# A change to a kernel

A Trainium2 kernel in raw Bass. Each change is traced through the code before it is run; then its result is given, and at the end why.

## The inputs

From the reference program:

~~~python
kernel_name = 'mk_xattn_ffn_d1_seqx_r4_b6be1d'
~~~

The reference program's inputs, by name, type and shape:

~~~text
x: float32 [8, 512, 256]
ctx_1024: float32 [8, 64, 256]
L0_xattn_Wq: float32 [256, 16, 64]
L0_xattn_bq: float32 [16, 64]
L0_xattn_Wk: float32 [256, 16, 64]
L0_xattn_bk: float32 [16, 64]
L0_xattn_Wv: float32 [256, 16, 64]
L0_xattn_bv: float32 [16, 64]
L0_xattn_Wo: float32 [16, 64, 256]
L0_xattn_bo: float32 [256]
L0_ffn_wq: float32 [256, 256]
L0_ffn_wk: float32 [256, 256]
L0_ffn_wv: float32 [256, 256]
L0_ffn_wo: float32 [256, 256]
L0_ffn_w1: float32 [256, 1024]
L0_ffn_w2: float32 [1024, 256]
L0_ffn_w3: float32 [256, 1024]
L0_ffn_attn_norm_w: float32 [256]
L0_ffn_ff_norm_w: float32 [256]
L0_ffn_moe_norm_w: float32 [256]
L0_ffn_router_w: float32 [256, 8]
L0_ffn_ew1: float32 [8, 256, 256]
L0_ffn_ew2: float32 [8, 256, 256]
L0_ffn_ew3: float32 [8, 256, 256]
~~~

## The kernel

This version passes the check below. Parts that the changes do not touch are left out, as marked.

~~~python
from contextlib import ExitStack
import concourse.bass as bass
from concourse import mybir
ALU = mybir.AluOpType
ACT = mybir.ActivationFunctionType
AX = mybir.AxisListType
F32 = mybir.dt.float32
F32R = mybir.dt.float32r
BF16 = mybir.dt.bfloat16
P = 128
B, S, D = 8, 512, 256
T = S // P
KD = D // P
CH, CHD, CK = 16, 64, 64
PAIRS = CH // 2
H, HD = 16, 16
NREP = 6
KREP = NREP * HD
MROWS = 3
G = H // 4
FF = 1024
FB = FF // P
E, EH = 8, 256
EB = EH // P
EPS = 1e-5
REG = S * B + P
XW = D + 4
MT = 2 * S * B // P + E
EW = (2 * KD + EB) * D
MASKED = -1e30
PBUF = 4
EW_EARLY = 6
Q_PART = (0, 0, 1, 1, 0, 2)
K_PART = (0, 1, 0, 1, 2, 0)
UNITS = 10
CHUNKS = 3
SHIFTS = ((0, 8), (8, 16))
PER = dict(
# ... lines 39 to 43 left out
    q_out=96, k_out=96, rep_q=96, rep_k=96, z=1,
# ... lines 45 to 50 left out
AHEAD = dict(fd_n=1, fd_ps=1, y=1, y_out=16)
def scores_of(grp):
    order = [("sc", grp, u) for u in range(6)] + [("va", grp, 0)]
    order += [("sc", grp, u) for u in range(6, 9)] + [("va", grp, 1), ("sc", grp, 9)]
    return order
SCORES = []
# ... lines 57 to 63 left out
CROSS = [
# ... lines 65 to 71 left out
ON_PE = ("x_turn", "m", "bqk", "cs", "vw", "ct", "cv")
def interleaved():
    first, last = CROSS.index(("bqk", 0)), CROSS.index(("ct", 3, 1))
    slots = [i for i, s in enumerate(CROSS) if s[0] in ON_PE and first <= i <= last]
    order, given = [], 0
    for i, s in enumerate(CROSS):
        order.append(s)
        if i in slots:
            want = (slots.index(i) + 1) * len(SCORES) // len(slots)
            order += SCORES[given:want]
            given = want
    return order
STEPS = interleaved() + [
# ... lines 85 to 98 left out
OF_PREVIOUS = ("sc", "va", "out_t")
def of_previous(step):
    return step[0][0] == "f" or step[0] in OF_PREVIOUS or step == ("shift", 1)
def steps_of(attention, net, ahead=True):
    if attention:
        first = [] if net else [("x_stats",), ("x_apply",)]
        return first + [s for s in STEPS if (net or not of_previous(s)) and (ahead or s[0][:2] != "nx")]
    return [("shift", 1), ("f_hb",)] + SCORES + [("out_t", G - 1), ("f_o_turn",), ("f_wo",), ("f_wo_sq",), ("f_o_norm",), ("f_h_turn",), ("f_yb",)]
def ending():
    order = []
    for m in range(FB + 1):
        if m < FB:
            order += [("fu", m, 0), ("fu", m, 1), ("gate", m), ("mix", m), ("fg", m, 0), ("fg", m, 1)]
        if m:
            order += [("fd", m - 1, 0), ("fd", m - 1, 1), ("mix_sq", m - 1), ("mix_y", m - 1)]
    return order + [("f_end",), ("f_scale",)]
def up_banks(b, m):
    return ((0, 1) if b is None else (2, 3)) if m % 2 and (b is None or m < 3) else (4, 5)
def rep_at(h):
    return h % (H // KD) * KD + h // (H // KD)
def score_rows(u):
    if u < 4:
        return [(u, 0, 0)]
    if u < 8:
        return [(u - 4, 1, 0), (u - 4, 3, 384)]
    return [(2 * (u - 8), 2, 0), (2 * (u - 8) + 1, 2, 256)]
def prob_at(j, kb):
    return (j * 512, 2048 + j * 512, 4096 + j * 256, 2048 + j * 512 + 384)[kb]
def xattn_ffn(nc, A, out):
    per = PER
    counted = {}
    with ExitStack() as ctx:
        def sb(name, shape, dt=F32):
            return ctx.enter_context(nc.sbuf_tensor(name, shape, dt))
        def sem(name):
            return ctx.enter_context(nc.semaphore(name))
        freed = sem("freed")
        sems = {n: sem(n) for n in per}
        kv_out = [sem(f"p0_kv_out{i}") for i in range(4)]
        p0 = {n: sem("p0_" + n) for n in ("w_first", "bias_ps", "w_early", "w_mid", "w_late", "norms", "split_hi", "split", "ident", "const", "iota", "tr_ps", "tr_sb", "kv_ps", "kv_sb", "bk")}
        moe = {n: sem("moe_" + n) for n in ("table_step", "table", "ids_off", "ids", "ew_in", "zero", "xT_ps", "xT", "up_ps", "th", "u", "g", "gT_ps", "gT", "dn_ps", "eo")}
        xs_in = [sem(f"xs_in{i}") for i in range(4)]
        eo_out = [sem(f"eo_out{i}") for i in range(4)]
# ... lines 142 to 146 left out
        wo = sb("wo", [P, KD, D])
        w1 = sb("w1", [P, 2, KD, FF], F32R)
        w3 = sb("w3", [P, 2, KD, FF], F32R)
        w2 = sb("w2", [P, FB, D])
        bq = sb("bq", [P, PAIRS])
        bk = sb("bk", [P, PAIRS])
        bv = sb("bv", [P, PAIRS])
# ... lines 154 to 157 left out
        ident = sb("ident", [P, P])
# ... lines 159 to 175 left out
        with nc.sbuf_tensor("hT", [P, 2, KD, S], F32R) as hT:
            pass
        room = sb("room", [P, 28672])
        def part(a, n):
            return room[:, a:a + n]
        wo_c = part(5120, PAIRS * D).rearrange("p (a n) -> p a n", a=PAIRS)
        wqT = part(7168, PAIRS * D).rearrange("p (a n) -> p a n", a=PAIRS)
        k_bd = part(9216, PAIRS * P).rearrange("p (a n) -> p a n", a=PAIRS)
        v_bd = part(10240, PAIRS * P).rearrange("p (a n) -> p a n", a=PAIRS)
# ... lines 185 to 197 left out
        oT = part(4096, 1024).rearrange("p (k n) -> p k n", k=KD)
        xh = part(4096, 1024).rearrange("p (t d) -> p t d", t=T)
        wq_c = part(11264, 2048).rearrange("p (k n) -> p k n", k=KD)
        wk_c = part(13312, 2048).rearrange("p (k n) -> p k n", k=KD)
        wv_c = part(15360, 2048).rearrange("p (k n) -> p k n", k=KD)
        ctx_in = part(17408, 1024).rearrange("p (t n) -> p t n", t=4)
        ctxT = part(18432, 1024).rearrange("p (k n) -> p k n", k=KD)
        bias_in = part(19456 + 3 * 512, P)[0:3 * PAIRS, :]
        kv_st = part(19456, 2048).rearrange("p (i n) -> p i n", i=4)
        w13_in = [part(15360 + i * KD * FF, KD * FF).rearrange("p (k n) -> p k n", k=KD) for i in range(2)]
        ew = part(5120, E * EW)
        base2 = 5120 + E * EW + 16
        xs = part(base2 - 16, 4 * XW).rearrange("p (i n) -> p i n", i=4)
# ... lines 211 to 222 left out
        hb = sb("hb", [P, T, D])
        xnT = sb("xnT", [P, KD, S])
        xn2T = sb("xn2T", [P, KD, S])
        o_tok = sb("o_tok", [P, T, D])
        parts = [xnT[:, :, :].rearrange("p k n -> p (k n)").bitcast(BF16).rearrange("p (a n) -> p a n", a=4),
                 part(13312, 1024).bitcast(BF16).rearrange("p (a n) -> p a n", a=4),
                 part(14336, 1024).bitcast(BF16).rearrange("p (a n) -> p a n", a=4)]
        rest = xin[:, :, :].rearrange("p t d -> p (t d)").rearrange("p (i n) -> p i n", i=2)
# ... lines 231 to 249 left out
        ahead = sb("ahead", [P, T + 1, E])
# ... lines 251 to 266 left out
        first = sb("first", [P, E + 1])
# ... lines 268 to 280 left out
        ps = ctx.enter_context(nc.psum_tensor("ps", [P, 8 * 512], F32))
        def bank(i, n=512, at=0):
            return ps[:, i * 512 + at:i * 512 + at + n]
        def internal(name, shape, dt=F32):
            return nc.dram_tensor(name, shape, dt, kind="Internal").ap()
        kt_d = internal("kt_d", (PAIRS, P, B * CK))
        vt_d = internal("vt_d", (PAIRS, P, B * CK))
# ... lines 288 to 291 left out
        def done(ins, name, n=1):
            counted[name] = counted.get(name, 0) + n
            return ins.then_inc(sems[name], n)
        def need(eng, b, name, k):
            eng.wait_ge(sems[name], b * per[name] + k + AHEAD.get(name, 0))
        def before(eng, b, name):
            if not (isinstance(b, int) and b == 0):
                eng.wait_ge(sems[name], b * per[name] + AHEAD.get(name, 0))
        def carry_wait():
            nc.vector.memset(spare[:, :], 0.0)
        def in_batches(eng, walk, before_last=lambda: None):
            walk(0, None)
            for b in range(1, B):
                walk(b, b - 1)
            before_last()
            walk(None, B - 1)
        def walked(b, c, end=False):
            return ending() if end else steps_of(b is not None, c is not None, b != B - 1)
        def in_tiles(eng, walk, peeled=1):
            for q in range(peeled):
                walk(q, q == 0, False)
            with eng.Fori(peeled, MT // 4 - 1, 1) as q:
                walk(q, False, False)
            walk(MT // 4 - 1, False, True)
        x_v = A["x"].rearrange("b (t p) d -> b p t d", p=P)
        o_v = out.rearrange("b (t p) d -> b p t d", p=P)
        def at_batch(v, b):
            return v[b:b + 1, :, :, :].rearrange("a p t d -> p (a t) d") if isinstance(b, int) else v[bass.ds(b, 1), :, :, :].rearrange("a p t d -> p (a t) d")
        def span(b, n):
            return slice(b * n, (b + 1) * n) if isinstance(b, int) else bass.ds(b * n, n)
        block = ctx.enter_context(nc.Block())
        @block.sync
        def _(sp):
            def load_x(b):
                before(sp, b, "xb")
                before(sp, b, "xn1")
                done(sp.dma_start(xin[:, :, :], at_batch(x_v, b)), "x_in", 16)
            def load_kv(b):
                before(sp, b, "vw_ps")
                for dst, src in ((k_bd, kt_d), (v_bd, vt_d)):
                    for i in range(2):
                        half = slice(i * CHD, (i + 1) * CHD)
                        done(sp.dma_start(dst[half, :, i * CK:(i + 1) * CK],
                                          src.rearrange("a p n -> p a n")[half, :, span(b, CK)]), "kv_in", 16)
            def send_shifts(b, i):
                first_head, end_head = SHIFTS[i]
                need(sp, b, "mT_sb", i + 1)
                for r in range(MROWS):
                    done(sp.dma_start(q_rep[KREP + r:KREP + r + 1, rep_at(first_head):rep_at(end_head - 1) + 1:KD, :],
                                      mT[r * H + first_head:r * H + end_head, i, :]), f"m_row{i}", 16)
            for i, src in enumerate(("L0_xattn_bq", "L0_xattn_bk", "L0_xattn_bv")):
                sp.dma_start(bias_in[i * PAIRS:(i + 1) * PAIRS, :], A[src].rearrange("h d -> (h d)").rearrange("(a p) -> a p", p=P)).then_inc(p0["w_first"], 16)
            sp.dma_start(ctx_in, A["ctx_1024"].rearrange("b k m -> (b k) m").rearrange("(t p) m -> p t m", p=P)).then_inc(p0["w_first"], 16)
            for dst, src, name in ((wq_c, "L0_xattn_Wq", "w_first"), (wk_c, "L0_xattn_Wk", "w_early"), (wv_c, "L0_xattn_Wv", "w_early")):
                for k in range(KD):
                    sp.dma_start(dst[:, k, :], A[src].rearrange("m h d -> m (h d)")[k * P:(k + 1) * P, :]).then_inc(p0[name], 16)
            sp.dma_start(wo_c[:, :, :], A["L0_xattn_Wo"].rearrange("h d m -> (h d) m").rearrange("(a p) m -> p a m", p=P)).then_inc(p0["w_mid"], 16)
            sp.dma_start(bo_bc[:, :], A["L0_xattn_bo"].partition_broadcast(P)).then_inc(p0["w_mid"], 16)
            load_x(0)
            for i in range(2 * PAIRS):
                sp.wait_ge(p0["kv_sb"], i + 1)
                sp.dma_start((kt_d, vt_d)[i % 2][i // 2, :, :], kv_st[:, i % 4, :]).then_inc(kv_out[i % 4], 16)
            for i in range(4):
                sp.wait_ge(kv_out[i], 16 * 2 * PAIRS // 4)
            sp.wait_ge(p0["const"], 9)
            load_kv(0)
            def load_late_weights():
                for dst, src in ((wq, "L0_ffn_wq"), (wk, "L0_ffn_wk")):
                    sp.dma_start(dst[:, :, :], A[src].rearrange("(k p) n -> p k n", p=P)).then_inc(p0["w_late"], 16)
                sp.dma_start(wv[:, :, 0:D], A["L0_ffn_wv"].rearrange("(k p) n -> p k n", p=P)).then_inc(p0["w_late"], 16)
                sp.dma_start(wv[:, :, D:D + E], A["L0_ffn_router_w"].rearrange("(k p) n -> p k n", p=P)).then_inc(p0["w_late"], 16)
                for dst, src in ((wo, "L0_ffn_wo"), (w13_in[0], "L0_ffn_w1"), (w13_in[1], "L0_ffn_w3"), (w2, "L0_ffn_w2")):
                    sp.dma_start(dst[:, :, :], A[src].rearrange("(k p) n -> p k n", p=P)).then_inc(p0["w_late"], 16)
                for dst, src in ((aw_bc, "L0_ffn_attn_norm_w"), (fw_bc, "L0_ffn_ff_norm_w"), (mw_bc, "L0_ffn_moe_norm_w")):
                    sp.dma_start(dst[:, :], A[src].partition_broadcast(P)).then_inc(p0["w_late"], 16)
            def tiles(q, is_first, is_last):
                for i in range(4):
                    row = sp.value_load(table[0:1, 1, span(q * 4 + i, 1)], min_val=0, max_val=E * REG)
                    if not is_first:
                        sp.wait_ge(moe["xT_ps"], q * 4 + i - 3)
                        sp.wait_ge(moe["ids"], q * 4 + i - 3)
                        sp.sem_inc(freed, 1)
                    sp.dma_start(xs[:, i, 0:D + 1], xs_d[bass.ds(row, P), 0:D + 1]).then_inc(xs_in[i], 16)
            def load_experts(experts):
                for e in experts:
                    up = ew[:, e * EW:e * EW + 2 * KD * D].rearrange("p (k i n) -> p k i n", k=KD, i=2)
                    down = ew[:, e * EW + 2 * KD * D:(e + 1) * EW].rearrange("p (m n) -> p m n", m=EB)
                    for dst, w in ((up[:, :, 0, :], "L0_ffn_ew1"), (up[:, :, 1, :], "L0_ffn_ew3"), (down, "L0_ffn_ew2")):
                        sp.dma_start(dst, A[w][e, :, :].rearrange("(k p) n -> p k n", p=P)).then_inc(moe["ew_in"], 16)
            def experts_first():
                sp.wait_ge(moe["table"], 2)
# ... lines 383 to 387 left out
                sp.dma_start(xs_d[E * REG:, D:D + 1], pad_ids[:, E:E + 1].bitcast(F32), allow_slow_non_contiguous=True).then_inc(moe["zero"], 16)
                sp.wait_ge(sems["va_ps"], B * per["va_ps"])
                sp.wait_ge(sems["b_ps"], B * per["b_ps"])
                load_experts(range(EW_EARLY, E))
                sp.wait_ge(moe["zero"], 16 * 2 * (E + 1))
                sp.wait_ge(sems["scat"], B * per["scat"])
                tiles(0, True, False)
            def batch(b, c, end=False):
                if c is not None:
                    send_shifts(c, 1)
                if b is not None:
                    if c is None:
                        load_late_weights()
                    for a in range(4):
                        for i, name in enumerate(("part1", "part2", "part3")):
                            need(sp, b, name, a + 1)
                            done(sp.dma_start(parts_d[i, a // 2, :, a % 2, :], parts[i][:, a, :]), ("q_out", "k_out")[a // 2], 16)
                    if c is not None:
                        need(sp, c, "b_ps", per["b_ps"])
                        sp.sem_inc(freed, 1)
                    need(sp, b, "k_out", per["k_out"])
                    for j in range(NREP):
                        src = parts_d[K_PART[j], 1, :, :, :].rearrange("(h d) a n -> d h (a n)", d=HD)
                        done(sp.dma_start(k_rep[j:KREP:NREP, :, :].rearrange("d (h a) n -> d h (a n)", a=KD), src), "rep_k", 16)
                    if not (isinstance(b, int) and b == B - 1):
                        load_kv(b + 1)
                        load_x(b + 1)
                    send_shifts(b, 0)
                    if b == B - 1:
                        need(sp, b, "pv_ps", per["pv_ps"])
                        need(sp, b, "q_out", per["q_out"])
                        sp.sem_inc(freed, 1)
                        need(sp, b, "scat", per["scat"])
                        load_experts(range(EW_EARLY))
                if b is None:
                    experts_first()
                elif c is not None:
                    need(sp, c, "y", 1)
                    done(sp.dma_start(at_batch(y_d, c), hb[:, :, :]), "y_out", 16)
            in_batches(sp, batch)
            sp.wait_ge(sems["y_out"], (B - 1) * per["y_out"] + AHEAD["y_out"])
            for q in range(1, B):
                tiles(q, False, False)
# ... lines 431 to 437 left out
            def load_pair(n):
                sp.dma_start(pair[:, n % PBUF, :, :, :].rearrange("p t k d -> p t (k d)"), at_batch(pairs_v, n)).then_inc(got[n % PBUF], 16)
            def send_out(n):
                sp.wait_ge(fin["y"], n + 1)
                sp.dma_start(at_batch(o_v, n), y_home[n]).then_inc(fin["out"], 16)
# ... lines 443 to 457 left out
        def _(pool):
# ... lines 459 to 491 left out
            for n, pattern, start, by_row in ((E, [[1, E]], -E, 0), (E, [[4, E]], 0, 0), (S * B // P, [[P, S * B // P]], 0, 0), (MT, [[1, MT]], 0, 0),
                                              (E + 1, [[P, E + 1]], 2 * B * S, 1), (2 * B * T, [[2 * P, B * T], [1, 2]], 0, 2)):
                g.iota(iotas[:, at:at + n], pattern=pattern, base=start, channel_multiplier=by_row).then_inc(p0["iota"], 1)
                at += n
            pool.wait_ge(p0["w_mid"], 16 * 2)
            def carry_wait(i):
                g.tensor_tensor(spare_p[:, i:i + 1], neg_half[:, 0:1], neg_half[:, 0:1], ALU.mult)
            def batch(b, c, end=False):
                steps = {"pool_a": 0, "pool_f": 1 if end else 0}
                def rsqrt(n, dst, src, over, name, count, ve):
                    k, w = steps[count], src.shape[-1]
                    steps[count] += 1
                    done(g.tensor_tensor(ve[:, k, 0:w], src, eps[:, over, 0:w], ALU.add), count)
                    need(pool, n, count, k + 1)
                    done(g.tensor_tensor(dst, ve[:, k, 0:w], neg_half[:, 0:w], ALU.pow), name)
                def crossed(t):
                    need(pool, b, "mv2", t + 1)
                    rsqrt(b, rs2[:, t:t + 1], mv2[:, t, 1:2], 0, "rstd2", "pool_a", ve_a)
                for step in walked(b, c, end):
# ... lines 511 to 515 left out
                        done(g.tensor_tensor(rs1[:, :], ve_n[:, :], neg_half[:, :], ALU.pow), "rstd1")
                    elif step[0] == "x_turn":
                        if c is None:
                            for i in range(4):
                                pool.wait_ge(kv_out[i], 16 * 2 * PAIRS // 4)
                            pool.wait_ge(p0["bk"], 1)
                        else:
                            need(pool, c, "pT_ps", 2 * T)
                            need(pool, c, "scat", per["scat"])
                        carry_wait(2)
                        done(g.tensor_copy(bq_bc, bq[:, :].unsqueeze(2).to_broadcast([P, PAIRS, P])), "bq")
                    elif step[0] == "f_hb":
                        before(pool, c, "y_out")
                        need(pool, c, "xn2", T)
                        carry_wait(1)
                        done(g.tensor_copy(hb[:, :, :], xn[:, :, :]), "hb")
                    elif step[0] == "x_bias":
# ... lines 533 to 588 left out
                def row_ids(t, i, used):
                    g.tensor_copy(ids_off[:, i:i + 1], spare_off[:, span(t, 1)]).then_inc(moe["ids_off"], 1)
                    pool.wait_ge(moe["ids_off"], t + 1)
                    pool.wait_ge(xs_in[i], used * 16 + 16)
                    if not (isinstance(used, int) and used == 0):
                        pool.wait_ge(eo_out[i], used * 16)
                    g.tensor_tensor(ids_u[:, i:i + 1], xs[:, i, D:D + 1].bitcast(mybir.dt.uint32), ids_off[:, i:i + 1], ALU.add).then_inc(moe["ids"], 1)
# ... lines 596 to 612 left out
        def _(pe):
            mm, tr = nc.tensor.matmul, nc.tensor.transpose
            pe.wait_ge(p0["ident"], 2)
            pe.wait_ge(p0["w_first"], 16 * 6)
            tr(bank(7, 3 * PAIRS), bias_in[:, :], ident[0:3 * PAIRS, 0:3 * PAIRS]).then_inc(p0["bias_ps"], 1)
            blocks = [(ctx_in[:, t, k * P:(k + 1) * P]) for k in range(KD) for t in range(4)]
            blocks += [(wq_c[:, k, a * P:(a + 1) * P]) for k in range(KD) for a in range(PAIRS)]
            for i, src in enumerate(blocks):
                last = tr(bank(i // 4, P, i % 4 * P), src, ident[:, :])
                if i % 4 == 3:
                    last.then_inc(p0["tr_ps"], 1)
            pe.wait_ge(p0["tr_sb"], 6)
            pe.wait_ge(p0["w_early"], 16 * 4)
            pe.wait_ge(p0["bk"], 3)
            for i in range(2 * PAIRS):
                if i >= 2:
                    pe.wait_ge(p0["kv_sb"], i - 1)
                w = (wk_c, wv_c)[i % 2]
                for k in range(KD):
                    last = mm(bank(6 + i % 2), w[:, k, (i // 2) * P:(i // 2 + 1) * P], ctxT[:, k, :], start=(k == 0), stop=(k == KD - 1))
                last.then_inc(p0["kv_ps"], 1)
            pe.wait_ge(p0["w_mid"], 16 * 2)
            pe.wait_ge(p0["ident"], 10)
            pe.wait_ge(p0["const"], 9)
            pe.wait_ge(p0["iota"], 3)
            pe.wait_ge(p0["kv_sb"], 16)
            def v_at(kb, h):
                return (kb * H + h) * (HD + 1)
            def batch(b, c, end=False):
                def turn(n, src, banks, waits, name, halves=(0, 1)):
                    for t2 in halves:
                        for w, count in waits(t2):
                            need(pe, n, w, count)
                        for k in range(KD):
                            for t in (2 * t2, 2 * t2 + 1):
                                last = tr(bank(banks[t2], P, (k * 2 + t % 2) * P), src[:, t, k * P:(k + 1) * P], ident[:, :])
                        done(last, name)
                for step in walked(b, c, end):
                    kind = step[0]
                    if kind == "x_turn":
                        turn(b, xh, (0, 1), lambda t2: [("xn1", 1), (("m_act", "m_dve")[t2], 1)], "xT1")
                    elif kind == "m":
                        i = step[1]
# ... lines 656 to 714 left out
                    elif kind == "qk":
                        a = step[1]
                        if a == 0:
                            if c is None:
                                pe.wait_ge(p0["w_late"], 16 * 11)
                            need(pe, b, "xn2T", 2)
                        w = (wq, wk)[a // 2]
                        for k in range(KD):
# ... lines 723 to 736 left out
                    elif kind == "max":
                        hp, t = step[1:]
                        nmax = hp * T + t
                        if nmax == 0:
                            need(pe, b, "slot", 1)
                            need(pe, b, "rep_q", per["rep_q"])
                            need(pe, b, "rep_k", per["rep_k"])
                            if c is None:
                                pe.wait_ge(p0["split"], 2)
                            else:
                                need(pe, c, "fu_g", 2)
                        elif nmax >= 2:
                            need(pe, b, "a_max", nmax - 1)
# ... lines 750 to 814 left out
                    elif kind == "fu":
                        m, i = step[1:]
                        if m == 0:
                            need(pe, c, "hT_lo", 2)
                        elif m == 1:
                            if b is not None:
                                need(pe, b, "v_sb", T)
                        else:
# ... lines 823 to 839 left out
            in_batches(pe, batch)
            pe.wait_ge(sems["b_exp"], B * per["b_exp"])
            pe.wait_ge(moe["table"], 2)
            pe.wait_ge(moe["ew_in"], 16 * 3 * E)
            def tiles(q, is_first, is_last):
                def turn_x(t, i):
                    pe.wait_ge(xs_in[i % 4], (q + i // 4) * 16 + 16)
                    if not (is_first and i < 2):
                        pe.wait_ge(moe["xT"], t - 1)
                    for k in range(KD):
                        last = tr(bank(i % 2, P, k * P), xs[:, i % 4, k * P:(k + 1) * P], ident[:, :])
                    last.then_inc(moe["xT_ps"], 1)
                def up(t, i):
                    at = pe.value_load(table[0:1, 0, span(t, 1)], min_val=0, max_val=(E - 1) * EW)
                    pe.wait_ge(moe["xT"], t + 1)
                    if not (is_first and i < 2):
                        pe.wait_ge(moe["g"], t - 1)
                    for k in range(KD):
                        last = mm(bank(2 + i % 2), xsT[:, i % 2, k * P:(k + 1) * P], ew[:, bass.ds(at + k * 2 * D, 2 * D)], start=(k == 0), stop=(k == KD - 1))
                    last.then_inc(moe["up_ps"], 1)
                def turn_g(t, i):
                    pe.wait_ge(moe["g"], t + 1)
                    if not (is_first and i < 2):
                        pe.wait_ge(moe["gT"], t - 1)
                    for k in range(EB):
                        last = tr(bank(4 + i % 2, P, k * P), e_g[:, i % 2, k * P:(k + 1) * P], ident[:, :])
                    last.then_inc(moe["gT_ps"], 1)
                def down(t, i):
                    at = pe.value_load(table[0:1, 0, span(t, 1)], min_val=0, max_val=(E - 1) * EW)
                    pe.wait_ge(moe["gT"], t + 1)
                    if not (is_first and i < 2):
                        pe.wait_ge(moe["eo"], t - 1)
                    for m in range(EB):
                        last = mm(bank(6 + i % 2, D), e_gT[:, i % 2, m * P:(m + 1) * P], ew[:, bass.ds(at + KD * 2 * D + m * D, D)], start=(m == 0), stop=(m == EB - 1))
                    last.then_inc(moe["dn_ps"], 1)
                if is_first:
                    turn_x(0, 0)
                for i in range(4):
                    t = q * 4 + i
                    up(t, i)
                    if is_first and i == 2:
                        pe.wait_ge(sems["hT_lo"], B * per["hT_lo"])
                    if not (is_first and i == 0):
                        turn_g(t - 1, (i - 1) % 4 + (0 if i else 8))
# ... lines 884 to 894 left out
        def _(act):
            fn = nc.scalar.activation
            for i in range(6):
                act.wait_ge(p0["tr_ps"], i + 1)
                src = bank(i)
                if i < 2:
                    fn(ctxT[:, i, :], src, ACT.Copy).then_inc(p0["tr_sb"], 1)
                else:
                    k, a0 = (i - 2) // 2, (i - 2) % 2 * 4
                    fn(wqT[:, a0:a0 + 4, k * P:(k + 1) * P], src.rearrange("p (a n) -> p a n", a=4), ACT.Copy).then_inc(p0["tr_sb"], 1)
            for i in range(2 * PAIRS):
                act.wait_ge(p0["kv_ps"], i + 1)
                if i == 0:
                    act.wait_ge(p0["bk"], 3)
                if i >= 4:
                    act.wait_ge(kv_out[i % 4], 16 * (i // 4))
                if i % 2 == 0:
                    fn(kv_st[:, i % 4, :], bank(6 + i % 2), ACT.Identity, bias=bk[:, i // 2:i // 2 + 1], scale=CHD ** -0.5).then_inc(p0["kv_sb"], 1)
                else:
                    fn(kv_st[:, i % 4, :], bank(6 + i % 2), ACT.Identity, bias=bv[:, i // 2:i // 2 + 1]).then_inc(p0["kv_sb"], 1)
            act.wait_ge(p0["kv_sb"], 16)
            def batch(b, c, end=False):
                def spread(n, dst, banks, src_name, name, halves=(0, 1)):
                    for t2 in halves:
                        need(act, n, src_name, t2 + 1)
                        done(fn(dst[:, :, t2 * 2 * P:(t2 + 1) * 2 * P], bank(banks[t2]).rearrange("p (k n) -> p k n", k=KD), ACT.Copy), name)
                for step in walked(b, c, end):
                    kind = step[0]
                    if kind == "x_turn":
                        spread(b, xnT, (0, 1), "xT1", "xnT")
                    elif kind == "m" and step[1] % 2 == 0:
                        i = step[1]
# ... lines 927 to 971 left out
                    elif kind == "route" and step[1] == 0:
# ... lines 973 to 977 left out
                        for j in range(NREP):
                            src = parts_d[Q_PART[j], 0, :, :, :].rearrange("(h d) a n -> d h (a n)", d=HD)
                            done(act.dma_start(q_rep[j:KREP:NREP, :, :].rearrange("d (h a) n -> d h (a n)", a=KD), src), "rep_q", 16)
                        if c is None:
                            act.wait_ge(p0["w_late"], 16 * 11)
                            for w, src in zip((w1, w3), w13_in):
                                fn(w[:, 0, :, :], src, ACT.Copy).then_inc(p0["split_hi"], 1)
                    elif kind == "sc":
                        grp, u = step[1:]
                        n = grp * UNITS + u
# ... lines 988 to 1038 left out
                def x_out(t, i):
                    act.wait_ge(moe["xT_ps"], t + 1)
                    if not (is_first and i < 2):
                        act.wait_ge(moe["up_ps"], t - 1)
                    fn(xsT[:, i % 2, :], bank(i % 2, D), ACT.Copy).then_inc(moe["xT"], 1)
                def eo_copy(t, i, sent):
                    if sent is not None:
                        act.wait_ge(eo_out[i], sent * 16)
                    act.wait_ge(moe["dn_ps"], t + 1)
                    fn(eo[:, i, :], bank(6 + i % 2, D), ACT.Copy).then_inc(moe["eo"], 1)
# ... lines 1049 to 1068 left out
        def _(dve):
            v = nc.vector
            dve.wait_ge(p0["bias_ps"], 1)
            for i, (dst, scale) in enumerate(((bq, 1.0), (bk, CHD ** -0.5), (bv, 1.0))):
                v.tensor_scalar(dst[:, :], bank(7, PAIRS, i * PAIRS), scale, None, ALU.mult).then_inc(p0["bk"], 1)
            dve.wait_ge(p0["bk"], 3)
            dve.wait_ge(p0["const"], 9)
            dve.wait_ge(p0["iota"], 9)
            at = 0
            for dst, n, scale in ((e_less, E, 1.0), (e_row, E, REG / 4), (tile_at, S * B // P, 1.0), (tile_no, MT, 1.0),
                                  (pad_ids, E + 1, 1.0), (ids_all, 2 * B * T, 1.0)):
                v.tensor_scalar(dst[:, :], iotas[:, at:at + n], scale, None, ALU.mult).then_inc(p0["const"], 1)
                at += n
            dve.wait_ge(p0["const"], 15)
            n_link = [0]
            def chain(ins):
                n_link[0] += 1
                ins.then_inc(moe["table_step"], 1)
                dve.wait_ge(moe["table_step"], n_link[0])
            def make_table():
                dve.wait_ge(sems["slot"], B)
                counts = ahead[:, 0, :]
                v.tensor_tensor(n_tiles[:, :], counts, e_row[:, :], ALU.add).then_inc(moe["table_step"], 1)
# ... lines 1092 to 1123 left out
            def batch(b, c, end=False):
                links = [0]
                def link(ins):
                    links[0] += 1
                    done(ins, "dve_step")
                    need(dve, b, "dve_step", links[0])
                def per_tile(x):
                    return x.unsqueeze(2).to_broadcast([P, T, E])
                def per_expert(x):
                    return x.unsqueeze(1).to_broadcast([P, T, E])
                def normed(t):
                    need(dve, b, "rstd2", t + 1)
                    if t == 0 and c is not None:
                        need(dve, c, "hb", 1)
                        need(dve, c, "scat", per["scat"])
                    done(v.tensor_scalar(xn[:, t, :], x1[:, t, :], mv2[:, t, 0:1], rs2[:, t:t + 1], ALU.subtract, ALU.mult), "xn2")
                for step in walked(b, c, end):
# ... lines 1141 to 1196 left out
                    elif kind == "qk":
                        a = step[1]
                        if a == 0 and c is None:
                            dve.wait_ge(p0["w_late"], 16 * 11)
                            for w in (aw_bc, fw_bc, mw_bc):
                                v.tensor_scalar(w[:, :], w[:, :], float(D) ** 0.5, None, ALU.mult).then_inc(p0["norms"], 1)
                            dve.wait_ge(p0["norms"], 3)
                        need(dve, b, "part1", a + 1)
                        if a >= 2:
# ... lines 1206 to 1211 left out
                    elif kind == "route":
# ... lines 1213 to 1216 left out
                        else:
# ... lines 1218 to 1231 left out
                            else:
                                done(v.tensor_tensor(maskb[:, :, :], mask1, mask2, ALU.add), "mask")
                                done(v.tensor_copy(gate_all[:, span(b, 2 * T)], gate_b[:, :, :].rearrange("p t k -> p (t k)")), "slot_copy")
                                if c is None:
                                    for i, (w, src) in enumerate(zip((w1, w3), w13_in)):
                                        dve.wait_ge(p0["split_hi"], i + 1)
                                        v.tensor_tensor(w[:, 1, :, :], src, w[:, 0, :, :].bitcast(F32), ALU.subtract).then_inc(p0["split"], 1)
                    elif kind == "slots":
                        need(dve, b, "rank_ps", 1)
                        count = bank(0, T * E, T * E).rearrange("p (t e) -> p t e", t=T)
# ... lines 1242 to 1349 left out
                def g_out(t, i):
                    dve.wait_ge(moe["gT_ps"], t + 1)
                    if not (is_first and i < 2):
                        dve.wait_ge(moe["dn_ps"], t - 1)
                    v.tensor_copy(e_gT[:, i % 2, :], bank(4 + i % 2, D)).then_inc(moe["gT"], 1)
# ... lines 1355 to 1371 left out
_INS = ['x', 'ctx_1024', 'L0_xattn_Wq', 'L0_xattn_bq', 'L0_xattn_Wk', 'L0_xattn_bk', 'L0_xattn_Wv', 'L0_xattn_bv',
# ... lines 1373 to 1375 left out
def kernel(**inputs):
# ... lines 1377 to 1381 left out
    for name in _INS:
        a = np.ascontiguousarray(inputs[name])
        arrays[f"in_{name}"] = a
        args[name] = nc.dram_tensor(f"in_{name}", a.shape, mybir.dt.from_np(a.dtype), kind="ExternalInput").ap()
    out = nc.dram_tensor("out_x", (B, S, D), F32, kind="ExternalOutput").ap()
# ... lines 1387 to 1390 left out
~~~

## The check

Each version is built for the chip and then run in the instruction-level simulator with its race detector on. The run must end, and the outputs must be finite and agree with the reference within bounds. A version can fail by a data race, a semaphore race, a deadlock, NaN or inf, wrong values, a read of memory that it has not written, or a refusal by the build. The simulator fills memory that was never written with NaN and refuses most reads of bytes that still belong to an earlier tile.

## Change 1, to the kernel above

~~~diff
--- before.py
+++ after.py
@@ -99,10 +99,23 @@
 OF_PREVIOUS = ("sc", "va", "out_t")
 def of_previous(step):
     return step[0][0] == "f" or step[0] in OF_PREVIOUS or step == ("shift", 1)
+def first_walk():
+    order = [("x_stats",), ("x_apply",)]
+    n = 0
+    for s in STEPS:
+        if of_previous(s):
+            continue
+        order.append(s)
+        at_max = s[0] == "max" and (s[1] * T + s[2]) % 3 == 2
+        for _ in range(1 if s == ("slots",) or at_max else 2 if s[0] == "v" else 0):
+            if n < 2 * PAIRS:
+                order.append(("kv", n))
+                n += 1
+    assert n == 2 * PAIRS, n
+    return order + [("w_split",)]
 def steps_of(attention, net, ahead=True):
     if attention:
-        first = [] if net else [("x_stats",), ("x_apply",)]
-        return first + [s for s in STEPS if (net or not of_previous(s)) and (ahead or s[0][:2] != "nx")]
+        return [s for s in STEPS if ahead or s[0][:2] != "nx"] if net else first_walk()
     return [("shift", 1), ("f_hb",)] + SCORES + [("out_t", G - 1), ("f_o_turn",), ("f_wo",), ("f_wo_sq",), ("f_o_norm",), ("f_h_turn",), ("f_yb",)]
 def ending():
     order = []
@@ -135,7 +148,7 @@
         freed = sem("freed")
         sems = {n: sem(n) for n in per}
         kv_out = [sem(f"p0_kv_out{i}") for i in range(4)]
-        p0 = {n: sem("p0_" + n) for n in ("w_first", "bias_ps", "w_early", "w_mid", "w_late", "norms", "split_hi", "split", "ident", "const", "iota", "tr_ps", "tr_sb", "kv_ps", "kv_sb", "bk")}
+        p0 = {n: sem("p0_" + n) for n in ("w_first", "bias_ps", "w_early", "w_mid", "w_late", "w_up", "kv0_ps", "norms", "split_hi", "split", "ident", "const", "iota", "tr_ps", "tr_sb", "kv_ps", "kv_sb", "bk")}
         moe = {n: sem("moe_" + n) for n in ("table_step", "table", "ids_off", "ids", "ew_in", "zero", "xT_ps", "xT", "up_ps", "th", "u", "g", "gT_ps", "gT", "dn_ps", "eo")}
         xs_in = [sem(f"xs_in{i}") for i in range(4)]
         eo_out = [sem(f"eo_out{i}") for i in range(4)]
@@ -198,13 +211,12 @@
         oT = part(4096, 1024).rearrange("p (k n) -> p k n", k=KD)
         xh = part(4096, 1024).rearrange("p (t d) -> p t d", t=T)
         wq_c = part(11264, 2048).rearrange("p (k n) -> p k n", k=KD)
-        wk_c = part(13312, 2048).rearrange("p (k n) -> p k n", k=KD)
-        wv_c = part(15360, 2048).rearrange("p (k n) -> p k n", k=KD)
-        ctx_in = part(17408, 1024).rearrange("p (t n) -> p t n", t=4)
-        ctxT = part(18432, 1024).rearrange("p (k n) -> p k n", k=KD)
-        bias_in = part(19456 + 3 * 512, P)[0:3 * PAIRS, :]
-        kv_st = part(19456, 2048).rearrange("p (i n) -> p i n", i=4)
-        w13_in = [part(15360 + i * KD * FF, KD * FF).rearrange("p (k n) -> p k n", k=KD) for i in range(2)]
+        wk_c = part(15360, 2048).rearrange("p (k n) -> p k n", k=KD)
+        wv_c = part(17408, 2048).rearrange("p (k n) -> p k n", k=KD)
+        ctx_in = part(20480, 1024).rearrange("p (t n) -> p t n", t=4)
+        ctxT = part(19456, 1024).rearrange("p (k n) -> p k n", k=KD)
+        bias_in = part(21504, P)[0:3 * PAIRS, :]
+        w13_in = [part(11264 + i * KD * FF, KD * FF).rearrange("p (k n) -> p k n", k=KD) for i in range(2)]
         ew = part(5120, E * EW)
         base2 = 5120 + E * EW + 16
         xs = part(base2 - 16, 4 * XW).rearrange("p (i n) -> p i n", i=4)
@@ -224,6 +236,7 @@
         xnT = sb("xnT", [P, KD, S])
         xn2T = sb("xn2T", [P, KD, S])
         o_tok = sb("o_tok", [P, T, D])
+        kv_st = [t[:, 2 * i:2 * i + 2, :].rearrange("p t d -> p (t d)") for t in (hb, o_tok) for i in range(2)]
         parts = [xnT[:, :, :].rearrange("p k n -> p (k n)").bitcast(BF16).rearrange("p (a n) -> p a n", a=4),
                  part(13312, 1024).bitcast(BF16).rearrange("p (a n) -> p a n", a=4),
                  part(14336, 1024).bitcast(BF16).rearrange("p (a n) -> p a n", a=4)]
@@ -348,19 +361,12 @@
             sp.dma_start(wo_c[:, :, :], A["L0_xattn_Wo"].rearrange("h d m -> (h d) m").rearrange("(a p) m -> p a m", p=P)).then_inc(p0["w_mid"], 16)
             sp.dma_start(bo_bc[:, :], A["L0_xattn_bo"].partition_broadcast(P)).then_inc(p0["w_mid"], 16)
             load_x(0)
-            for i in range(2 * PAIRS):
-                sp.wait_ge(p0["kv_sb"], i + 1)
-                sp.dma_start((kt_d, vt_d)[i % 2][i // 2, :, :], kv_st[:, i % 4, :]).then_inc(kv_out[i % 4], 16)
-            for i in range(4):
-                sp.wait_ge(kv_out[i], 16 * 2 * PAIRS // 4)
-            sp.wait_ge(p0["const"], 9)
-            load_kv(0)
             def load_late_weights():
                 for dst, src in ((wq, "L0_ffn_wq"), (wk, "L0_ffn_wk")):
                     sp.dma_start(dst[:, :, :], A[src].rearrange("(k p) n -> p k n", p=P)).then_inc(p0["w_late"], 16)
                 sp.dma_start(wv[:, :, 0:D], A["L0_ffn_wv"].rearrange("(k p) n -> p k n", p=P)).then_inc(p0["w_late"], 16)
                 sp.dma_start(wv[:, :, D:D + E], A["L0_ffn_router_w"].rearrange("(k p) n -> p k n", p=P)).then_inc(p0["w_late"], 16)
-                for dst, src in ((wo, "L0_ffn_wo"), (w13_in[0], "L0_ffn_w1"), (w13_in[1], "L0_ffn_w3"), (w2, "L0_ffn_w2")):
+                for dst, src in ((wo, "L0_ffn_wo"), (w2, "L0_ffn_w2")):
                     sp.dma_start(dst[:, :, :], A[src].rearrange("(k p) n -> p k n", p=P)).then_inc(p0["w_late"], 16)
                 for dst, src in ((aw_bc, "L0_ffn_attn_norm_w"), (fw_bc, "L0_ffn_ff_norm_w"), (mw_bc, "L0_ffn_moe_norm_w")):
                     sp.dma_start(dst[:, :], A[src].partition_broadcast(P)).then_inc(p0["w_late"], 16)
@@ -410,9 +416,22 @@
                         src = parts_d[K_PART[j], 1, :, :, :].rearrange("(h d) a n -> d h (a n)", d=HD)
                         done(sp.dma_start(k_rep[j:KREP:NREP, :, :].rearrange("d (h a) n -> d h (a n)", a=KD), src), "rep_k", 16)
                     if not (isinstance(b, int) and b == B - 1):
-                        load_kv(b + 1)
+                        if c is not None:
+                            load_kv(b + 1)
                         load_x(b + 1)
                     send_shifts(b, 0)
+                    if c is None:
+                        for i in range(4):
+                            sp.wait_ge(kv_out[i], 16 * 2 * PAIRS // 4)
+                        sp.sem_inc(freed, 1)
+                        load_kv(b + 1)
+                    if c is None:
+                        need(sp, b, "q_out", per["q_out"])
+                        need(sp, b, "pv_ps", per["pv_ps"])
+                        need(sp, b, "scat", per["scat"])
+                        sp.sem_inc(freed, 1)
+                        for dst, src in zip(w13_in, ("L0_ffn_w1", "L0_ffn_w3")):
+                            sp.dma_start(dst, A[src].rearrange("(k p) n -> p k n", p=P)).then_inc(p0["w_up"], 16)
                     if b == B - 1:
                         need(sp, b, "pv_ps", per["pv_ps"])
                         need(sp, b, "q_out", per["q_out"])
@@ -516,16 +535,20 @@
                         done(g.tensor_tensor(rs1[:, :], ve_n[:, :], neg_half[:, :], ALU.pow), "rstd1")
                     elif step[0] == "x_turn":
                         if c is None:
-                            for i in range(4):
-                                pool.wait_ge(kv_out[i], 16 * 2 * PAIRS // 4)
+                            pool.wait_ge(p0["tr_sb"], 6)
                             pool.wait_ge(p0["bk"], 1)
                         else:
                             need(pool, c, "pT_ps", 2 * T)
+                            if c == 0:
+                                pool.wait_ge(p0["split"], 2)
                             need(pool, c, "scat", per["scat"])
                         carry_wait(2)
                         done(g.tensor_copy(bq_bc, bq[:, :].unsqueeze(2).to_broadcast([P, PAIRS, P])), "bq")
                     elif step[0] == "f_hb":
                         before(pool, c, "y_out")
+                        if c == 0:
+                            for i in range(2):
+                                pool.wait_ge(kv_out[i], 16 * 2 * PAIRS // 4)
                         need(pool, c, "xn2", T)
                         carry_wait(1)
                         done(g.tensor_copy(hb[:, :, :], xn[:, :, :]), "hb")
@@ -624,18 +647,18 @@
             pe.wait_ge(p0["tr_sb"], 6)
             pe.wait_ge(p0["w_early"], 16 * 4)
             pe.wait_ge(p0["bk"], 3)
-            for i in range(2 * PAIRS):
+            for i, w in enumerate((wk_c, wk_c, wv_c, wv_c)):
                 if i >= 2:
-                    pe.wait_ge(p0["kv_sb"], i - 1)
-                w = (wk_c, wv_c)[i % 2]
-                for k in range(KD):
-                    last = mm(bank(6 + i % 2), w[:, k, (i // 2) * P:(i // 2 + 1) * P], ctxT[:, k, :], start=(k == 0), stop=(k == KD - 1))
-                last.then_inc(p0["kv_ps"], 1)
+                    pe.wait_ge(sems["kv_in"], 16 * (i - 1))
+                for a in range(4):
+                    pa = i % 2 * 4 + a
+                    for k in range(KD):
+                        last = mm(bank(6 + i % 2, CK, a * CK), w[:, k, pa * P:(pa + 1) * P], ctxT[:, k, 0:CK], start=(k == 0), stop=(k == KD - 1))
+                last.then_inc(p0["kv0_ps"], 1)
             pe.wait_ge(p0["w_mid"], 16 * 2)
             pe.wait_ge(p0["ident"], 10)
             pe.wait_ge(p0["const"], 9)
             pe.wait_ge(p0["iota"], 3)
-            pe.wait_ge(p0["kv_sb"], 16)
             def v_at(kb, h):
                 return (kb * H + h) * (HD + 1)
             def batch(b, c, end=False):
@@ -649,7 +672,17 @@
                         done(last, name)
                 for step in walked(b, c, end):
                     kind = step[0]
-                    if kind == "x_turn":
+                    if kind == "kv":
+                        i = step[1]
+                        if i >= 2:
+                            pe.wait_ge(p0["kv_sb"], i - 1)
+                        else:
+                            pe.wait_ge(sems["kv_in"], 64)
+                        w = (wk_c, wv_c)[i % 2]
+                        for k in range(KD):
+                            last = mm(bank(6 + i % 2), w[:, k, (i // 2) * P:(i // 2 + 1) * P], ctxT[:, k, :], start=(k == 0), stop=(k == KD - 1))
+                        last.then_inc(p0["kv_ps"], 1)
+                    elif kind == "x_turn":
                         turn(b, xh, (0, 1), lambda t2: [("xn1", 1), (("m_act", "m_dve")[t2], 1)], "xT1")
                     elif kind == "m":
                         i = step[1]
@@ -716,7 +749,7 @@
                         a = step[1]
                         if a == 0:
                             if c is None:
-                                pe.wait_ge(p0["w_late"], 16 * 11)
+                                pe.wait_ge(p0["w_late"], 16 * 9)
                             need(pe, b, "xn2T", 2)
                         w = (wq, wk)[a // 2]
                         for k in range(KD):
@@ -741,9 +774,7 @@
                             need(pe, b, "slot", 1)
                             need(pe, b, "rep_q", per["rep_q"])
                             need(pe, b, "rep_k", per["rep_k"])
-                            if c is None:
-                                pe.wait_ge(p0["split"], 2)
-                            else:
+                            if c is not None:
                                 need(pe, c, "fu_g", 2)
                         elif nmax >= 2:
                             need(pe, b, "a_max", nmax - 1)
@@ -816,6 +847,8 @@
                         m, i = step[1:]
                         if m == 0:
                             need(pe, c, "hT_lo", 2)
+                            if c == 0:
+                                pe.wait_ge(p0["split"], 2)
                         elif m == 1:
                             if b is not None:
                                 need(pe, b, "v_sb", T)
@@ -902,17 +935,6 @@
                 else:
                     k, a0 = (i - 2) // 2, (i - 2) % 2 * 4
                     fn(wqT[:, a0:a0 + 4, k * P:(k + 1) * P], src.rearrange("p (a n) -> p a n", a=4), ACT.Copy).then_inc(p0["tr_sb"], 1)
-            for i in range(2 * PAIRS):
-                act.wait_ge(p0["kv_ps"], i + 1)
-                if i == 0:
-                    act.wait_ge(p0["bk"], 3)
-                if i >= 4:
-                    act.wait_ge(kv_out[i % 4], 16 * (i // 4))
-                if i % 2 == 0:
-                    fn(kv_st[:, i % 4, :], bank(6 + i % 2), ACT.Identity, bias=bk[:, i // 2:i // 2 + 1], scale=CHD ** -0.5).then_inc(p0["kv_sb"], 1)
-                else:
-                    fn(kv_st[:, i % 4, :], bank(6 + i % 2), ACT.Identity, bias=bv[:, i // 2:i // 2 + 1]).then_inc(p0["kv_sb"], 1)
-            act.wait_ge(p0["kv_sb"], 16)
             def batch(b, c, end=False):
                 def spread(n, dst, banks, src_name, name, halves=(0, 1)):
                     for t2 in halves:
@@ -920,7 +942,22 @@
                         done(fn(dst[:, :, t2 * 2 * P:(t2 + 1) * 2 * P], bank(banks[t2]).rearrange("p (k n) -> p k n", k=KD), ACT.Copy), name)
                 for step in walked(b, c, end):
                     kind = step[0]
-                    if kind == "x_turn":
+                    if kind == "kv":
+                        i = step[1]
+                        act.wait_ge(p0["kv_ps"], i + 1)
+                        if i >= 4:
+                            act.wait_ge(kv_out[i % 4], 16 * (i // 4))
+                        if i % 2 == 0:
+                            fn(kv_st[i % 4], bank(6 + i % 2), ACT.Identity, bias=bk[:, i // 2:i // 2 + 1], scale=CHD ** -0.5).then_inc(p0["kv_sb"], 1)
+                        else:
+                            fn(kv_st[i % 4], bank(6 + i % 2), ACT.Identity, bias=bv[:, i // 2:i // 2 + 1]).then_inc(p0["kv_sb"], 1)
+                        act.wait_ge(p0["kv_sb"], i + 1)
+                        act.dma_start((kt_d, vt_d)[i % 2][i // 2, :, :], kv_st[i % 4]).then_inc(kv_out[i % 4], 16)
+                    elif kind == "w_split":
+                        act.wait_ge(p0["w_up"], 32)
+                        for w, src in zip((w1, w3), w13_in):
+                            fn(w[:, 0, :, :], src, ACT.Copy).then_inc(p0["split_hi"], 1)
+                    elif kind == "x_turn":
                         spread(b, xnT, (0, 1), "xT1", "xnT")
                     elif kind == "m" and step[1] % 2 == 0:
                         i = step[1]
@@ -978,10 +1015,6 @@
                         for j in range(NREP):
                             src = parts_d[Q_PART[j], 0, :, :, :].rearrange("(h d) a n -> d h (a n)", d=HD)
                             done(act.dma_start(q_rep[j:KREP:NREP, :, :].rearrange("d (h a) n -> d h (a n)", a=KD), src), "rep_q", 16)
-                        if c is None:
-                            act.wait_ge(p0["w_late"], 16 * 11)
-                            for w, src in zip((w1, w3), w13_in):
-                                fn(w[:, 0, :, :], src, ACT.Copy).then_inc(p0["split_hi"], 1)
                     elif kind == "sc":
                         grp, u = step[1:]
                         n = grp * UNITS + u
@@ -1080,6 +1113,15 @@
                 v.tensor_scalar(dst[:, :], iotas[:, at:at + n], scale, None, ALU.mult).then_inc(p0["const"], 1)
                 at += n
             dve.wait_ge(p0["const"], 15)
+            dve.wait_ge(p0["bk"], 3)
+            for i in range(4):
+                dve.wait_ge(p0["kv0_ps"], i + 1)
+                to, bias, scale = ((k_bd, bk, CHD ** -0.5), (v_bd, bv, 1.0))[i // 2]
+                which = slice(i % 2 * 4, i % 2 * 4 + 4)
+                for half in range(2):
+                    rows = slice(half * CHD, (half + 1) * CHD)
+                    done(v.scalar_tensor_tensor(to[rows, which, half * CK:(half + 1) * CK], bank(6 + i % 2, 4 * CK).rearrange("p (a n) -> p a n", a=4)[rows, :, :], scale,
+                                                bias[rows, which].unsqueeze(2).to_broadcast([CHD, 4, CK]), ALU.mult, ALU.add), "kv_in", 8)
             n_link = [0]
             def chain(ins):
                 n_link[0] += 1
@@ -1197,7 +1239,7 @@
                     elif kind == "qk":
                         a = step[1]
                         if a == 0 and c is None:
-                            dve.wait_ge(p0["w_late"], 16 * 11)
+                            dve.wait_ge(p0["w_late"], 16 * 9)
                             for w in (aw_bc, fw_bc, mw_bc):
                                 v.tensor_scalar(w[:, :], w[:, :], float(D) ** 0.5, None, ALU.mult).then_inc(p0["norms"], 1)
                             dve.wait_ge(p0["norms"], 3)
@@ -1232,10 +1274,10 @@
                             else:
                                 done(v.tensor_tensor(maskb[:, :, :], mask1, mask2, ALU.add), "mask")
                                 done(v.tensor_copy(gate_all[:, span(b, 2 * T)], gate_b[:, :, :].rearrange("p t k -> p (t k)")), "slot_copy")
-                                if c is None:
-                                    for i, (w, src) in enumerate(zip((w1, w3), w13_in)):
-                                        dve.wait_ge(p0["split_hi"], i + 1)
-                                        v.tensor_tensor(w[:, 1, :, :], src, w[:, 0, :, :].bitcast(F32), ALU.subtract).then_inc(p0["split"], 1)
+                    elif kind == "w_split":
+                        for i, (w, src) in enumerate(zip((w1, w3), w13_in)):
+                            dve.wait_ge(p0["split_hi"], i + 1)
+                            v.tensor_tensor(w[:, 1, :, :], src, w[:, 0, :, :].bitcast(F32), ALU.subtract).then_inc(p0["split"], 1)
                     elif kind == "slots":
                         need(dve, b, "rank_ps", 1)
                         count = bank(0, T * E, T * E).rearrange("p (t e) -> p t e", t=T)
~~~

### Trace

1. Hunks in order.
- `first_walk()` builds the walk with c None: 16 `("kv", n)` steps and a closing `("w_split",)`.
- `p0` gains `w_up` and `kv0_ps`.
- Room: `wk_c` 15360–17408, `wv_c` 17408–19456, `ctxT` 19456–20480, `ctx_in` 20480–21504, `bias_in` 21504–21632, `w13_in` 11264–15360.
- `kv_st` becomes halves of `hb` and `o_tok`.
- SP: the kv stores and `load_kv(0)` go; w1/w3 leave the late weights; `load_kv(1)` moves after the `kv_out` waits; the w13 loads go to `w_up`.
- Pool: new waits at `x_turn` and `f_hb`.
- PE: short K/V matmuls for batch 0, kv steps, `w_late` 9, `split` wait moved to `fu`.
- ACT: kv steps with their own DMAs, and `w_split`.
- DVE: writes `k_bd`/`v_bd` for batch 0, `w_late` 9, `w_split`.

2. Late weight count. Remaining DMAs: wq, wk, wv, router, wo, w2, and three norm vectors, 9 in all. PE and DVE wait for `16 * 9`, which matches. `w_up` gets 2 DMAs and ACT waits for 32.

3. Batch 0 K/V on PE. `enumerate((wk_c, wk_c, wv_c, wv_c))` uses banks 6, 7, 6, 7; a runs 0..3 and pa is 0..3 or 4..7. Each group writes 64 columns at a*64, up to 256. Do several `start=True` in one bank spoil sums? The Trainium skill's PSUM page says that `first_mm` clears bits, not data. Each group closes before the next opens, so finished columns stay. `ctxT[:, k, 0:CK]` is batch 0, since `ctx_1024` is flattened as (b k).

4. Reuse of banks 6 and 7. i=2 waits `kv_in` >= 16, i=3 waits >= 32. DVE does two instructions of 8 per i, so 16 stands after i=0 and 32 after i=1. Bank 7 held the bias transpose; PE has waited `bk` 3 first. No bank overlap there.

5. Semaphore total. DVE adds 4*2*8 = 64, the same as four load DMAs of 16. Can load_kv(1) satisfy an early wait? SP issues it after `vw_ps` and after all `kv_out`; those come after kv steps for which PE waited `kv_in` 64. No mixing. An increment of 8 on a compute instruction is unusual: the skill's overview speaks of 1 for compute semaphores. The printed helper passes any n. This leaves some build risk.

6. DVE operands. Output rows 0–63 or 64–127, PSUM input the same rows, bias the same rows `[64,4]` broadcast to `[64,4,64]`. One PSUM input, one SBUF input, immediate scale: legal. K is x*scale + bk, with bk already scaled as in the old ACT form. Columns `half*CK` match `i * CK` in `load_kv`. The zero blocks: old SP waited `const` 9 before load_kv(0), and DVE waits `const` 9 and then 15 before writing.

7. Does this new DVE block stop someone? It waits for `kv0_ps`, which needs `tr_sb` 6 from ACT, `w_early` 4 DMAs, and `bk` 3 given earlier by DVE itself. PE's later `const` and `iota` waits come after. No cycle.

8. kv steps. PE kv 0 and 1 wait `kv_in` 64, so DVE has left banks 6 and 7. kv 2 waits `kv_sb` 1, kv 15 waits `kv_sb` 14. ACT waits `kv_ps` i+1, writes `kv_st[i % 4]`, waits `kv_sb` i+1, issues the DMA; at i=4 it waits `kv_out[0]` 16, at i=15 `kv_out[3]` 48. The removed ACT wait on `bk` 3 is carried by PE's own `bk` wait through `kv_ps`. The final sum per slot is 64 and SP waits `16 * 2 * PAIRS // 4` = 64.

9. PE removed `kv_sb` 16. Who protects banks 6 and 7 of kv 14 and 15 afterwards? ACT evacuates them in its walk 0, before its later steps; PE in walk 1 depends on ACT's `x_turn` spread and `m_act`. Whether qk, v or max use banks 6 and 7 within walk 0 is in left-out lines. The score steps, interleaved among the cross steps, are absent from walk 0, which fits free banks, but this cannot be proved here.

10. Room lifetimes. `wk_c`, `wv_c`, `ctxT` now live through walk 0. 15360–19456 previously held w1/w3 from the start of walk 0 until the split, so users before max 0 avoided it. After that, `load_experts(range(EW_EARLY, E))`, 14336–17408, waits `va_ps` and `b_ps`, which suggests score users that start in walk 1. `ctxT` at 19456 sits where `kv_st` was. The new wait `tr_sb` 6 would cover `bq_bc` over `ctx_in` at 20480, not over `ctxT`. The address of `bq_bc` is left out, so this stays open.

11. w13 loads. `wq_c` (11264) is dead after `tr_sb`. `parts[1]` and `parts[2]` at 13312–15360: SP waited `k_out` full and waits `q_out` full, plus `pv_ps` and `scat`, the same set as used for early experts in 5120–14336. Next writers in walk 1: pool's `bq` waits `split` 2 when c == 0; the parts of batch 1 come later through bq. An `m` evacuation landing there before bq is not visible.

12. `hb` and `o_tok`. `hb` is written at `f_hb`, which waits `kv_out[0..1]` at 64 for c == 0. `o_tok` belongs to `out_t`, in walk 1 behind score slots beginning after `bqk` 0. SP loads batch 1 K/V only after all four `kv_out`, and the cross steps need that `kv_in`, so the order is inherited, assuming the hidden `kv_in` wait stands at or before `bqk`.

13. Deadlock over `w_split`. SP waits `pv_ps`, `q_out`, `scat` of batch 0, all products of walk 0; ACT waits `w_up`; DVE waits `split_hi`; pool in walk 1 waits `split`. SP's `kv_out` wait is fed by ACT, which needs SP's rep_k and shifts at most, issued earlier. `load_x(1)` is also earlier. No cycle.

14. `w1`/`w3` readers: `fu` m == 0 with c == 0 waits `split` 2, before the first use. PE's own order covers later m.

15. `assert n == 2 * PAIRS`: v gives 8 if there are four of them, slots 1, and maxima at 2, 5, 8, ... supply 7 by number 20. With T maxima per hp there are enough. Each engine ignores kinds without a branch, as far as printed.

16. Weighing: no printed line shows a fault. The riskiest access is the live `ctxT`/`wk_c` in room during walk 0; next is `o_tok` as staging, closed by the SP `kv_out` waits before `load_kv(b + 1)`. Batch and layout lines are partly left out. A pass is forecast; a data race would be the likeliest failure.

Verdict before the run: it passes the check (chance of passing: 73 in 100).

### Result

The version passed the check. It also gave the right result on a Trainium2 chip.

## Why change 1 passed

A near version deadlocked:

~~~text
DeadlockException: Deadlock detected!
simulate(): machine quiescent with 55 timeline(s) still parked — deadlock:
  core 0 I-10071: parked on SemWait { wait: SyncWait { sync_type: semaphore, id: 214, ant_name: Some("p0_kv_ps"), wait_mode: sem_ge_imm, wait_value: Some(15), wait_reg: None }, receive_overhead_ns: 4 }
  core 0 I-109: parked on SemWait { wait: SyncWait { sync_type: semaphore, id: 197, ant_name: Some("p0_kv_out2"), wait_mode: sem_ge_imm, wait_value: Some(64), wait_reg: None }, receive_overhead_ns: 0 }
[cut]
~~~

From that version to this one:

~~~diff
--- before.py
+++ after.py
@@ -417,11 +417,13 @@
                         done(sp.dma_start(k_rep[j:KREP:NREP, :, :].rearrange("d (h a) n -> d h (a n)", a=KD), src), "rep_k", 16)
                     if not (isinstance(b, int) and b == B - 1):
-                        if c is None:
-                            for i in range(4):
-                                sp.wait_ge(kv_out[i], 16 * 2 * PAIRS // 4)
-                            sp.sem_inc(freed, 1)
-                        load_kv(b + 1)
+                        if c is not None:
+                            load_kv(b + 1)
                         load_x(b + 1)
                     send_shifts(b, 0)
+                    if c is None:
+                        for i in range(4):
+                            sp.wait_ge(kv_out[i], 16 * 2 * PAIRS // 4)
+                        sp.sem_inc(freed, 1)
+                        load_kv(b + 1)
                     if c is None:
                         need(sp, b, "q_out", per["q_out"])
~~~

The easiest place to break was SP's wait for all four `kv_out` semaphores during the first walk. SP is one stream, so whatever stands behind that wait cannot feed the engines that must satisfy it. In the passing version `load_x(b + 1)` and `send_shifts(b, 0)` come first, then the waits, then `load_kv(b + 1)`.

The near version waited before both. Its message shows the cycle's two visible ends. I-109 waits for `p0_kv_out2` >= 64. That slot is fed by kv 2, 6, 10 and 14, four stores of 16. Another timeline waits for `p0_kv_ps` >= 15, which is `act.wait_ge(p0["kv_ps"], i + 1)` at i = 14. So PE never issued kv 14, ACT could not store it, and SP stayed parked. PE was likely held by a step before kv 14 that needs batch 1's x or the `mT` rows that `send_shifts(0, 0)` sends. The walk keeps the "nx" steps, which look ahead to the next batch. The message as printed does not name PE's wait, and the consumers of `x_in` and `m_row0` are left out, so which of the two calls closed the cycle is open.

The deciding rule comes from the code and the message: a wait must not precede, on its own stream, work that its increments depend on.

The trace in hindsight. Step 13 decided it: it lists SP's `kv_out` wait, finds the shifts and "`load_x(1)` is also earlier", and those are the two calls that the near version kept behind the wait. One false step, 13: "needs SP's rep_k and shifts at most". At least 7 of the 16 kv steps stand at max steps (16 less 8 for v, if four, less 1 for slots), behind `qk`, where PE waits `w_late` 16 * 9 = 144, also loaded by SP, though issued earlier. Steps 9 to 12 rested on left-out lines: banks 6 and 7 in the first walk, the address of `bq_bc`, room writers and the `kv_in` wait. The pass settles these for the simulator, as well as the build doubt of step 5 over increments of 8. The chip run gave the right result.

To carry over. When stores or other work move from a prologue into a walk shared by several engines, list for each new wait on the issuing stream everything queued behind it, and check that no step needed to satisfy that wait consumes any of it.
